# A change to a kernel

A Trainium2 kernel in raw Bass. Each change is traced through the code before it is run; then its result is given, and at the end why.

## The inputs

From the reference program:

~~~python
kernel_name = 'mk_seq_postln_d1_jaxref_r8_8f351b'
~~~

The reference program's inputs, by name, type and shape:

~~~text
L0_attn_x: float32 [8, 512, 128]
L0_attn_Wq: float32 [128, 1024]
L0_attn_Wk: float32 [128, 1024]
L0_attn_Wv: float32 [128, 1024]
L0_attn_Wo: float32 [1024, 128]
L0_attn_null_k: float32 [1, 16, 1, 64]
L0_attn_null_v: float32 [1, 16, 1, 64]
L0_attn_logit_scale: float32 [16]
L0_ffn_wg: float32 [32, 128]
L0_ffn_w1: float32 [32, 128, 128]
L0_ffn_w2: float32 [32, 128, 128]
L0_ffn_w3: float32 [32, 128, 128]
L0_ffn_sw1: float32 [128, 128]
L0_ffn_sw2: float32 [128, 128]
L0_ffn_sw3: float32 [128, 128]
~~~

## The kernel

This version passes the check below. Parts that the changes do not touch are left out, as marked.

~~~python
from contextlib import ExitStack
import concourse.bass as bass
from concourse import mybir
F32 = mybir.dt.float32
F16 = mybir.dt.float16
BF16 = mybir.dt.bfloat16
I32 = mybir.dt.int32
U32 = mybir.dt.uint32
ALU = mybir.AluOpType
ACT = mybir.ActivationFunctionType
AX = mybir.AxisListType.X
NB, T, C, H, D = 8, 512, 128, 16, 64
E, TOPK, NG = 32, 4, 8
N = NB * T
CAP = int(1.25 * N * TOPK / E)
NT = N // 128
ROW = 130
# ... lines 18 to 26 left out
PBUF = 3
# ... lines 28 to 32 left out
KQ_AT = (-11, -10, -10, -9)
# ... lines 34 to 38 left out
ND = 2
NE = E - ND
NA = 4
SHARED = -1
DENSE = ([(SHARED, b) for b in range(NB)] + [(d, b) for d in range(ND) for b in range(NB)]
         + [(ND + j, NB - 1) for j in range(NA)])
WEIGHTS = list(range(ND + NA))
SPLITS = [0, SHARED, *range(1, NA + ND)]
# ... lines 47 to 53 stand in the diff
NH = 16 * NB
SPARE_AT = 0
EARLY = ((("max", 1, 2), ("pair", 1), ("project qk",), ("high qk",), ("max", 0, 1), ("copy qk",), ("place",),
          ("place",), ("place",), ("project v",), ("max", 1, 1), ("copy v",), ("place",)),
# ... lines 58 to 78 left out
class Count:
    def __init__(self, sem):
        self.sem, self.n = sem, 0
    def up(self, by=1):
        self.n += by
        return (self.sem, self.n)
class Line:
    def __init__(self, e):
        self.e, self.met = e, {}
    def wait_ge(self, sem, value):
        if sem is not None and self.met.get(sem.num, 0) < value:
            self.met[sem.num] = value
            self.e.wait_ge(sem, value)
def bank_for(half=None):
    return 7 if half is None else 6 + half
def columns(name, q, half=None):
# ... lines 95 to 99 left out
def span(half=None):
    return (0, 4) if half is None else (2 * half, 2 * half + 2)
def last_of(half):
    return half[0] if half else 1
def plan(count):
    steps, marks = [], {}
# ... lines 106 to 111 left out
    def step(*what):
        steps.append(what)
    def mark(name, *key, by, n=1):
        marks[(name, *key)] = c[by].up(n)
# ... lines 116 to 231 left out
    def max_bank(n, part):
        base = mx_base[n // 2 * 2, part]
# ... lines 234 to 322 left out
    def finish(b, *half):
# ... lines 324 to 340 left out
        def dv(name, by="c_dv"):
            step(name, b, *half)
            mark(name, b, *half, by=by)
# ... lines 344 to 350 stand in the diff
                mark(f"{name} {h}", b, by="c_dv")
        part("stats", 0)
        yield
        part("stats", 1)
        yield
        dv("aggregate")
        yield
        if whole:
            step("deviation", b)
            mark("rs", b, by="c_pg")
        else:
            dv("epsilon")
# ... lines 363 to 389 left out
        for name in ("group max", "group top", "group drop", "masked", "top", "top index"):
            dv(name)
            yield
        dv("gate sum")
        dv("index float")
        yield
        dv("weight sum")
        part("one hot", 0)
        yield
        dv("weight eps")
        part("one hot", 1)
        yield
        dv("weight reciprocal")
        part("hot mask", 0)
# ... lines 404 to 409 stand in the diff
        mark("pos", b, *half, by="c_pm")
        yield from wait(7)
        if whole:
            step("place add", b)
# ... lines 414 to 419 stand in the diff
        part("pick", 1)
        yield
        dv("pick sum")
        yield
        dv("row")
        yield
        if whole:
            while left or ready:
                scatter()
# ... lines 429 to 434 stand in the diff
            for h in (0, 1):
                payload(h)
# ... lines 437 to 443 stand in the diff
        mark("yT", u, 0, by="c_pm")
        step("last copy", 0)
        mark("yc", u, 0, by="c_am")
# ... lines 447 to 451 left out
        step("first add")
        mark("xa", u, "first", by="c_dm")
        for half in (0, 1):
# ... lines 455 to 458 left out
        for half in (0, 1):
# ... lines 460 to 463 left out
        for half in (0, 1):
            step("last out", half)
            mark("wo", u, half, by="c_pm")
        for half in (0, 1):
# ... lines 468 to 508 left out
    def product(x_):
        ended = begun[:-1] if piece < len(DENSE) or len(begun) > 1 else begun[:]
# ... lines 511 to 519 left out
    def at(ms, fn, *args):
        todo.setdefault(ms, []).append((fn, args))
# ... lines 522 to 530 left out
    for u in range(4 * NB):
        o = 4 * u
        ahead = KQ_AT if u != 2 else (-11, -11, -10, -9)
# ... lines 534 to 680 left out
    halves = [finish(NB - 1, 0), finish(NB - 1, 1)]
    def upto(half, stage, part=None):
        key = (stage, NB - 1) if part else (stage, NB - 1, half)
        while key not in marks:
            next(halves[half])
    next(last)
    upto(0, "power")
    next(last)
    upto(1, "stats 1", True)
    upto(0, "normalize")
    upto(1, "power")
    while left:
# ... lines 693 to 702 stand in the diff
        left.extend((NB - 1, q, k) for q in range(*span(half)) for k in range(4))
        while left:
            scatter()
        if half == 0:
# ... lines 707 to 723 left out
    for x_ in range(1, NE):
# ... lines 725 to 727 left out
        if NA <= x_ + 3 < NE:
# ... lines 729 to 731 left out
        if x_ + 1 < NE:
            hidden(x_ + 1)
        if NA + 4 <= x_ + 4 < NE:
            step("load ring", x_ + 4)
        if x_ + 1 < NB:
            x1_in(x_ + 1)
        for k in forms[0:2] if x_ > 1 else ():
            step("form", k)
            forms.remove(k)
# ... lines 741 to 746 stand in the diff
    with ExitStack() as ctx:
        program(nc, ctx, x, Wq, Wk, Wv, Wo, null_k, null_v, logit_scale, wg, w1, w2, w3, sw1, sw2, sw3, out)
def program(nc, ctx, x, Wq, Wk, Wv, Wo, null_k, null_v, logit_scale, wg, w1, w2, w3, sw1, sw2, sw3, out):
    def sb(name, shape, dt):
        return ctx.enter_context(nc.sbuf_tensor(name, shape, dt))
    def sem(name):
        return ctx.enter_context(nc.semaphore(name))
    xe = nc.dram_tensor("xe_rows", (E * CAP, ROW), F32, kind="Internal").ap()
    y4 = nc.dram_tensor("y_rows", (N * TOPK, C), F32, kind="Internal").ap()
# ... lines 756 to 765 left out
    VL = sb("VL", [128, 2, 4, 4, 64], F16)
    PF = sb("PF", [128, PBUF, 1280], F32)
    PH = sb("PH", [128, PBUF, 1280], F16)
    PL = sb("PL", [128, PBUF, 1280], F16)
    Y = sb("Y", [128, 2, 4, 256], F32)
    R = sb("R", [128, 2, 128], F32)
    BIG = sb("BIG", [128, 2816], F32)
    YT = BIG[:, 0:1024].rearrange("p (a n) -> p a n", a=2)
    RT = sb("RT", [128, 512], F32)
# ... lines 775 to 782 left out
    WO = sb("WO", [128, 8, 128], F32)
# ... lines 784 to 786 left out
    X = sb("X", [128, 4, 128], F32)
    XR = sb("XR", [128, 4, 128], F32)
    XHL = sb("XHL", [128, 2, 1024], F16)
    X1 = sb("X1", [128, NT, 128], F32)
    X1T = sb("X1T", [128, 512], F32)
    PAY = sb("PAY", [128, 4, 4, ROW], F32)
    M0 = sb("M0", [128, 512], F32)
    JUNK = sb("JUNK", [128, 2, 512], F16)
    IDF = sb("IDF", [128, 128], F32)
# ... lines 796 to 808 left out
    XA = sb("XA", [128, 2, 4, 128], F32)
# ... lines 810 to 834 left out
    BASE = sb("BASE", [128, 2, 32], F32)
# ... lines 836 to 839 left out
    DF = sb("DF", [128, 4, 4], F32)
    DEST = sb("DEST", [128, 4, 4], I32)
    LS = sb("LS", [128, 3, 16], F32)
# ... lines 843 to 848 stand in the diff
    GA = sb("GA", [128, NA, 4], F32)
    PS = ctx.enter_context(nc.psum_tensor("PS", [128, 8, 512], F32))
    XH, XL = XHL[:, :, 0:512], XHL[:, :, 512:1024]
    XS = BIG[:, 1024:1536].bitcast(F16)
    STG16 = BIG[0:16, 2560:2816]
    spare = BIG[:, 2048:2560]
# ... lines 855 to 857 left out
    steps, marks, s = plan(lambda name: Count(sem(name)))
    def at(*key):
        if key in marks:
            return marks[key]
        assert key[1] < 0, key
        return None, 0
    s_zero, s_const, s_k2z, s_k2 = sem("s_zero"), sem("s_const"), sem("s_k2z"), sem("s_k2")
    s_pay0, s_fill, s_dz0, s_ls, s_ls8, s_wqs = (sem(n) for n in ("s_pay0", "s_fill", "s_dz0", "s_ls", "s_ls8", "s_wqs"))
    s_wh, s_wl = sem("s_wh"), sem("s_wl")
    l_wk, l_wq, l_ls, l_nc, l_wv, l_wo, l_wg, l_sw = (
        sem(n) for n in ("l_wk", "l_wq", "l_ls", "l_nc", "l_wv", "l_wo", "l_wg", "l_sw"))
    s_ve0, s_rs0 = sem("s_ve0"), sem("s_rs0")
    HIGH = {"k": 1, "q": 2, "v": 3}
# ... lines 871 to 884 stand in the diff
    x_b = x.rearrange("b (q p) c -> b p q c", p=128)
    def parts_of(name, b, half=None):
        if b < NB - 1:
            return ((name, b),)
        return tuple((name, b, h) for h in (0, 1) if half in (None, h))
    pay_rows = PAY[:, :, :, :].rearrange("p a b r -> p (a b) r")
    STG = X1[:, :, :].rearrange("p a b -> p (a b)")
    wq_f, wk_f, wv_f = STG[:, 0:1024], STG[:, 1024:2048], STG[:, 2048:3072]
    wqs, wqT = BIG[:, 0:1024], BIG[:, 1024:2048]
# ... lines 894 to 914 left out
    ph1, ph3, ph4, ph2 = flat(K1), flat(K2), flat(Q1), flat(Q2)
# ... lines 916 to 929 left out
    def words(t):
        return t.rearrange("p a n -> p (a n)").bitcast(F32) if len(t.shape) == 3 else t.bitcast(F32)
# ... lines 932 to 943 left out
    SETS = ([(three_of(ph4[:, 640 * j:640 * j + 384]), split_of(ph4[:, 640 * j + 384:640 * j + 640]), unit_done(LAST - 1))
# ... lines 945 to 951 left out
    SWS = JUNK[:, 0, :].rearrange("p (w n) -> p w n", w=2)
    PSF = PS[:, :, :].rearrange("p b n -> p (b n)")
    def out_of(k):
# ... lines 955 to 979 stand in the diff
            return EX[:, :, :]
        return PS[:, bank_for(*half), 64:128].rearrange("p (q e) -> p q e", e=32)
    def tensor(e):
# ... lines 983 to 994 left out
        def hidden(x_, tell):
            w.wait_ge(l_xt[x_ % 3], 16 * (x_ // 3 + 1))
            if x_ < NA:
                halves = SETS[x_][1]
                w.wait_ge(s_sh, SPLITS.index(x_) + 1)
                w.wait_ge(s_sl, SPLITS.index(x_) + 1)
            else:
                halves = EWS[(x_ - NA) % 4]
                w.wait_ge(s_wsh, x_ - NA + 1)
                w.wait_ge(s_wsl, x_ - NA + 1)
            w.wait_ge(s_sil, x_)
            w.wait_ge(s_hs, x_)
# ... lines 1007 to 1018 left out
        def product(x_, tell):
# ... lines 1020 to 1022 left out
            else:
                w2_x = EW[:, (x_ - NA) % 4, 2, :]
                w.wait_ge(l_w[(x_ - NA) % 4], 48 * ((x_ - NA) // 4 + 1))
            w.wait_ge(s_hs, x_ + 1)
            for tiles in (0, 1, 2, 3), (4,):
                w.wait_ge(s_oc, 5 * (x_ - 1) + tiles[-1] + 1)
# ... lines 1029 to 1065 left out
        for name, *a in steps:
# ... lines 1067 to 1145 left out
            elif name == "max pair":
                n, part, base, free = a
# ... lines 1148 to 1267 left out
            elif name == "last out":
# ... lines 1269 to 1272 left out
                w.wait_ge(*at("rc", NB - 1, half))
# ... lines 1274 to 1298 left out
            elif name == "places":
                b, *half, free = a
                bank, (q0, q1) = bank_for(*half), span(*half)
                w.wait_ge(s_const, 1)
# ... lines 1303 to 1305 left out
                if half:
                    w.wait_ge(*at("base", b - 1))
                    e.matmul(PS[:, bank, 128:192], IDF[:, :], BASE[:, b % 2, :].unsqueeze(1).broadcast_to((128, q1 - q0, 32)),
                             start=True, stop=False)
                for q in range(q0, q1):
                    for r in range(q + 1):
                        i = e.matmul(PS[:, bank, columns("places", q, *half)], LT[:, :] if r == q else ONES[:, :], MASK[:, r, :],
                                     start=(r == 0 and not half), stop=(r == q and (not half or q == q1 - 1)))
                if not half:
                    for r in range(q1):
                        i = e.matmul(PS[:, bank, 128:160], ONES[:, :], MASK[:, r, :], start=(r == 0), stop=(r == q1 - 1))
# ... lines 1317 to 1321 left out
            elif name == "dense up":
                dense_up(*a)
            elif name == "dense down":
# ... lines 1325 to 1345 stand in the diff
            w.wait_ge(*at("hidden", x_))
            w.wait_ge(s_hs, x_ - 1)
            if x_ == 0:
# ... lines 1349 to 1352 left out
        def outs(y_):
            w.wait_ge(s_gp, y_ + 1)
            w.wait_ge(s_ys[y_ % 4], 80 * (y_ // 4))
            if y_ == 0:
                w.wait_ge(*at("xh", NB - 1))
# ... lines 1358 to 1360 left out
            for k in range(5):
                e.activation(rows_of(y_)[:, k, :], out_of(k), ACT.Copy, scale=GATE[:, y_ % 8, k:k + 1]).then_inc(s_oc, 1)
# ... lines 1363 to 1379 left out
        def dense_silu(i):
            w.wait_ge(*at("dense up", i))
            w.wait_ge(s_dh, i - 1)
# ... lines 1383 to 1385 left out
        for name, *a in steps:
# ... lines 1387 to 1501 left out
            elif name == "x1 copy":
                b, *half = a
                q0, q1 = span(*half)
# ... lines 1505 to 1507 left out
                e.activation(X1T[:, t], PS[:, bank_for(*half), 256:512] if half else MISC, ACT.Copy).then_inc(s["c_am"], 1)
# ... lines 1509 to 1515 left out
            elif name == "payload":
                b, half = a
                w.wait_ge(*at("scat", b - 1, half))
                w.wait_ge(*at("filled", 0))
# ... lines 1520 to 1525 left out
            elif name == "x1 split":
# ... lines 1527 to 1530 left out
                w.wait_ge(l_xa[b - 3] if b >= 3 else None, 16)
                e.activation(X1S[:, b % 3, 0, :], X1[:, 4 * b:4 * b + 4, :].rearrange("p q c -> p (q c)"),
                             ACT.Copy).then_inc(s_xh, 1)
            elif name == "rows split":
# ... lines 1535 to 1539 left out
                e.activation(XS16[:, x_ % 2, 0, :].rearrange("p (k n) -> p k n", k=5), XE[:, x_ % 6, :, 0:128],
                             ACT.Copy).then_inc(s_rh, 1)
# ... lines 1542 to 1547 left out
            elif name == "outs":
                outs(*a)
            elif name == "dense silu":
                dense_silu(*a)
# ... lines 1552 to 1561 stand in the diff
        w = Line(e)
        n_ttr = 0
        wide = (128, 4, 32)
        g4 = lambda t: t.rearrange("p q (g i) -> p (q g) i", i=4)
        def chosen(b):
            return IFA[:, 4 * b:4 * b + 4, :]
        def logits(*half):
            return PS[:, bank_for(*half), 0:64 if half else 128].rearrange("p (q e) -> p q e", e=32)
        def hot_mask(q):
            with nc.allow_low_precision(reason="sums of four zeros and ones, at most 1"):
                return e.tensor_reduce(MASK[:, q, :], OH[:, q, :, :].rearrange("p k e -> p e k"), AX, ALU.add)
        def low_weights(x_):
            r = x_ - NA
# ... lines 1575 to 1579 left out
        def low_set(j):
            w.wait_ge(s_sh, SPLITS.index(j) + 1)
# ... lines 1582 to 1585 left out
        def times(x_):
# ... lines 1587 to 1592 left out
            e.tensor_tensor(HS[:, x_ % 2, :], PSF[:, 896:1536], SIL[:, x_ % 2, 0:640], ALU.mult).then_inc(s_hs, 1)
        def form_weights(k):
# ... lines 1595 to 1598 left out
            n0, number = (0, NE + d) if d < ND else (NT - 4, expert(d - ND))
            w.wait_ge(s_gw, k)
            e.scalar_tensor_tensor(out=KP[:, k % 2, n0:, :], in0=IFA[:, n0:, :], scalar=float(number), in1=KW[:, n0:, :],
                                   op0=ALU.is_equal, op1=ALU.mult).then_inc(s_kp, 1)
            w.wait_ge(s_kp, k + 1)
            e.tensor_reduce(gate_of(d, n0, NT), KP[:, k % 2, n0:, :], AX, ALU.add).then_inc(s_gw, 1)
        def dense_times(i):
            w.wait_ge(*at("dense up", i))
            w.wait_ge(s_dsil, i + 1)
            w.wait_ge(*at("dense down", i - 2))
            if i == 0:
# ... lines 1610 to 1617 stand in the diff
            for h in (0, 1):
# ... lines 1619 to 1625 stand in the diff
                return
            w.wait_ge(s_gw, WEIGHTS.index(d) + 1)
            for q in range(4):
                n = 4 * b + q
                r = e.scalar_tensor_tensor(out=X1[:, n, :], in0=PS[:, 7, q * 128:(q + 1) * 128], scalar=gate_of(d, n, n + 1),
                                           in1=X1[:, n, :], op0=ALU.mult, op1=ALU.add)
            r.then_inc(s_dacc, 1)
        for name, *a in steps:
            if name == "setup":
                e.memset(PAY[:, :, :, :], 0.0).then_inc(s_pay0, 1)
                w.wait_ge(s_pay0, 1)
                e.memset(pay_rows[:, :, 128:129].bitcast(I32), FAR).then_inc(s_fill, 1)
# ... lines 1638 to 1644 left out
                e.tensor_scalar(LS[:, 2, :], LS[:, 1, :], 0.125, None, ALU.mult).then_inc(s_ls8, 1)
# ... lines 1646 to 1648 left out
            elif name == "scale q":
                w.wait_ge(s_ls8, 1)
                w.wait_ge(l_wq, 16)
                e.tensor_tensor(wqs.rearrange("p (h d) -> p h d", h=16), wq_f.rearrange("p (h d) -> p h d", h=16),
                                LS[:, 2, :].unsqueeze(2).broadcast_to((128, 16, 64)), ALU.mult).then_inc(s_wqs, 1)
# ... lines 1654 to 1703 left out
            elif name == "max":
                n, part, base = a
# ... lines 1706 to 1812 left out
                e.tensor_scalar(VE[:, q], MV[:, q, 1], EPS, None, ALU.add).then_inc(s["c_dv"], 1)
            elif name == "logit max":
                b, *half = a
                q0, q1 = span(*half)
                w.wait_ge(*at("gate", b, *half))
                e.tensor_reduce(LMX[:, q0:q1], logits(*half), AX, ALU.max).then_inc(s["c_dm"], 1)
            elif name == "logit shift":
                b, *half = a
                q0, q1 = span(*half)
# ... lines 1822 to 1829 left out
                e.tensor_reduce(SM[:, q], powers(*half), AX, ALU.add).then_inc(s["c_dv"], 1)
# ... lines 1831 to 1834 left out
                e.tensor_reduce(GM[:, q, :].rearrange("p q g -> p (q g)"), g4(powers(*half)), AX, ALU.max).then_inc(s["c_dv"], 1)
# ... lines 1836 to 1841 left out
            elif name == "group drop":
                b, *half = a
                q0, q1 = span(*half)
# ... lines 1845 to 1847 left out
            elif name == "masked":
                b, *half = a
                q0, q1 = span(*half)
                drop = DROP[:, q0:q1, :].rearrange("p q g -> p (q g)").unsqueeze(2).broadcast_to((128, 8 * (q1 - q0), 4))
                w.wait_ge(*at("group drop", *a))
                e.tensor_tensor(g4(MS[:, q0:q1, :]), g4(powers(*half)), drop, ALU.subtract).then_inc(s["c_dv"], 1)
# ... lines 1854 to 1869 left out
                e.tensor_copy(chosen(b)[:, q, :], I8[:, q, 0:4]).then_inc(s["c_dv"], 1)
# ... lines 1871 to 1874 left out
                e.tensor_reduce(SW4[:, q], V8[:, q, 0:4], AX, ALU.add).then_inc(s["c_dv"], 1)
# ... lines 1876 to 1895 left out
            elif name in ("hot mask 0", "hot mask 1"):
                b, = a
                h = int(name[-1])
                w.wait_ge(*at("one hot 0" if b == NB - 1 and h == 0 else "one hot 1", b))
# ... lines 1900 to 1902 left out
                i.then_inc(s["c_dv"], 1)
            elif name == "place add":
                b, = a
                base, bank = BASE[:, b % 2, :], bank_for()
                w.wait_ge(*at("pos", b))
                w.wait_ge(*at("base", b - 1))
                e.tensor_tensor(POS[:, :, :], PS[:, bank, 0:128].rearrange("p (q e) -> p q e", e=32),
                                base.unsqueeze(1).broadcast_to((128, 4, 32)), ALU.add).then_inc(s["c_dm"], 1)
                e.tensor_tensor(BASE[:, (b + 1) % 2, :], PS[:, bank, 128:160], base, ALU.add).then_inc(s["c_dm"], 1)
            elif name in ("pick 0", "pick 1"):
                b, = a
                h = int(name[-1])
                w.wait_ge(*(at("pos", b, h) if b == NB - 1 else at("p", b)))
# ... lines 1916 to 1922 left out
                i.then_inc(s["c_dv"], 1)
            elif name == "pick sum":
# ... lines 1925 to 1927 left out
                e.tensor_reduce(PK[:, q, :].rearrange("p q k -> p (q k)"),
                                PO[:, q, :, :].rearrange("p q k e -> p (q k) e"), AX, ALU.add).then_inc(s["c_dv"], 1)
            elif name == "row":
                b, *half = a
                q = slice(*span(*half))
                w.wait_ge(*at("pick sum", *a))
                e.scalar_tensor_tensor(out=DF[:, q, :], in0=chosen(b)[:, q, :], scalar=float(CAP), in1=PK[:, q, :], op0=ALU.mult,
                                       op1=ALU.add)
                e.tensor_scalar(OV[:, q, :], PK[:, q, :], float(CAP), float(FAR), ALU.is_ge,
                                ALU.mult).then_inc(s["c_dv"], 1)
            elif name == "dest":
                b, *half = a
                q = slice(*span(*half))
                w.wait_ge(*at("row", *a))
                for h in half or (0, 1):
                    w.wait_ge(*at("scat", b - 1, h))
                w.wait_ge(*at("filled", 0))
                e.tensor_tensor(DEST[:, q, :], DF[:, q, :], OV[:, q, :], ALU.add).then_inc(s["c_dv"], 1)
            elif name == "payw":
                b, *half = a
                q0, q1 = span(*half)
                w.wait_ge(*at("weight reciprocal", *a))
                for h in half or (0, 1):
# ... lines 1951 to 1956 stand in the diff
                w.wait_ge(*at("pick sum", *a))
                w.wait_ge(*at("payw", *a))
                e.scalar_tensor_tensor(out=KW[:, 4 * b:4 * b + 4, :][:, q, :], in0=PK[:, q, :], scalar=float(CAP),
                                       in1=PAY[:, q, :, 129], op0=ALU.is_lt, op1=ALU.mult).then_inc(s["c_dv"], 1)
            elif name == "shift":
                b, half = a
                q = slice(*span(half))
                w.wait_ge(*at("power", *a))
                w.wait_ge(*at("normalize", b - 1))
                e.scalar_tensor_tensor(out=SH1[:, q], in0=MV[:, q, 0], scalar=-1.0, in1=RS[:, q], op0=ALU.mult,
                                       op1=ALU.mult).then_inc(s["c_ps"], 1)
            elif name == "x1 split":
# ... lines 1969 to 1972 left out
                w.wait_ge(l_xa[b - 3] if b >= 3 else None, 16)
                e.tensor_tensor(X1S[:, b % 3, 1, :], X1[:, 4 * b:4 * b + 4, :].rearrange("p q c -> p (q c)"),
                                X1S[:, b % 3, 0, :], ALU.subtract).then_inc(s_xl, 1)
            elif name == "rows split":
                x_, = a
                w.wait_ge(l_xe[x_ % 6], 16 * (x_ // 6 + 1))
                w.wait_ge(s_ys[x_ % 4], 80 * (x_ // 4 - 1) if x_ >= 8 else 0)
                e.tensor_copy(PLACE[:, x_ % 8, :], XE[:, x_ % 6, :, 128].bitcast(I32))
                e.tensor_copy(GATE[:, x_ % 8, :], XE[:, x_ % 6, :, 129]).then_inc(s_gp, 1)
                w.wait_ge(s_rh, x_ + 1)
                w.wait_ge(l_xt[(x_ - 2) % 3] if x_ >= 2 else None, 16 * ((x_ - 2) // 3 + 1))
                e.tensor_tensor(XS16[:, x_ % 2, 1, :].rearrange("p (k n) -> p k n", k=5), XE[:, x_ % 6, :, 0:128],
                                XS16[:, x_ % 2, 0, :].rearrange("p (k n) -> p k n", k=5), ALU.subtract).then_inc(s_rl, 1)
# ... lines 1986 to 1991 left out
            elif name == "form":
                form_weights(*a)
            elif name == "dense times":
# ... lines 1995 to 2016 stand in the diff
                w.wait_ge(s_add, i + 1)
                e.tensor_scalar(ve[:, 0:n], mv[:, 0:n, 1], EPS, None, ALU.add).then_inc(s_ve, 1)
            if i:
                n = parts[i - 1][2] - parts[i - 1][1]
                _, mv, _, rs, nb = stats((i - 1) % 3)
                w.wait_ge(s_rs, i)
                e.scalar_tensor_tensor(out=nb[:, 0:n], in0=mv[:, 0:n, 0], scalar=-1.0, in1=rs[:, 0:n], op0=ALU.mult,
                                       op1=ALU.mult).then_inc(s_nb, 1)
    def gpsimd(e):
        w = Line(e)
        last_xe, last_y4 = e.to_reg(NE * CAP - 1), e.to_reg(N * TOPK - 1)
        last_xe7 = e.to_reg((NE - NA) * CAP - 1)
        zeros = M0[:, 0:64].bitcast(F16)
        def spare_rows(k):
            kt = K2[:, k, :, :, :].rearrange("p b c (i d) -> p (b c i) d", d=128)
            qt = Q2[:, k, :, :, :].rearrange("p b c (i d) -> p (b c i) d", d=128)
            e.affine_select(out=kt, in_=SPK[:, :].unsqueeze(1).broadcast_to((128, 16, 128)), compare_op=ALU.is_ge, fill=0.0,
                            base=0, pattern=[[0, 16], [0, 128]], channel_multiplier=0)
            e.affine_select(out=qt, in_=zeros.unsqueeze(1).broadcast_to((128, 16, 128)), compare_op=ALU.is_ge, fill=-SPARE,
                            base=0, pattern=[[0, 16], [1, 128]], channel_multiplier=-1).then_inc(s_k2, 1)
        def weigh(i):
            n = parts[i][2] - parts[i][1]
            _, _, ve, rs, _ = stats(i % 3)
            w.wait_ge(s_ve, i + 1)
            e.tensor_tensor(rs[:, 0:n], ve[:, 0:n], MHALF[:, 0:n], ALU.pow).then_inc(s_rs, 1)
        for name, *a in steps:
            if name == "setup":
# ... lines 2044 to 2048 left out
                for t, v in ((IDF, 1.0), (ID16, 1.0), (IDB, 1.0), (SPK, SPARE)):
                    i = e.affine_select(out=t[:, :], in_=t[:, :], compare_op=ALU.not_equal, fill=v, base=0,
                                        pattern=[[-1, 128]], channel_multiplier=1)
                i.then_inc(s_k2z, 1)
                e.affine_select(out=M0[:, 384:512], in_=M0[:, 384:512], compare_op=ALU.is_ge, fill=NEG, base=0,
                                pattern=[[-1, 128]], channel_multiplier=1)
                e.affine_select(out=LATER[:, :], in_=LATER[:, :], compare_op=ALU.is_ge, fill=NEG, base=0,
                                pattern=[[1, 128]], channel_multiplier=-1)
# ... lines 2057 to 2062 stand in the diff
                                pattern=[[0, 128]], channel_multiplier=1).then_inc(s_k2z, 1)
                w.wait_ge(s_k2z, 2)
                for k in range(3):
                    spare_rows(k)
# ... lines 2067 to 2075 left out
            elif name == "max null":
# ... lines 2077 to 2079 left out
                e.tensor_tensor(NMD[:, u % 2, :, :], negated(u), null_of(u), ALU.add).then_inc(s["c_nm"], 1)
            elif name == "shares":
# ... lines 2082 to 2085 left out
                e.tensor_tensor(ratios(b)[:, :, 4 * g:4 * g + 4].rearrange("p q (pp ab) -> p q pp ab", pp=2),
                                RD[:, u % 2, :, :].rearrange("p (pp ab) q -> p q pp ab", pp=2),
                                PN[:, u % 3, :, :].rearrange("p q (ab pp) -> p q pp ab", ab=2),
                                ALU.mult).then_inc(s["c_sh"], 1)
            elif name == "low p":
# ... lines 2091 to 2095 left out
                e.tensor_tensor(PL[:, n % PBUF, :], PF[:, n % PBUF, :], PH[:, n % PBUF, :], ALU.subtract).then_inc(s["c_lp"], 1)
            elif name == "deviation":
# ... lines 2098 to 2100 left out
                e.tensor_scalar(VE[:, :], MV[:, :, 1], EPS, None, ALU.add).then_inc(s_ve0, 1)
                w.wait_ge(s_ve0, 2 * b + 1)
                e.tensor_tensor(RS[:, :], VE[:, :], MHALF[:, :], ALU.pow).then_inc(s_rs0, 1)
                e.tensor_scalar(NME[:, :], MV[:, :, 0], -1.0, None, ALU.mult).then_inc(s_ve0, 1)
                w.wait_ge(s_rs0, b + 1)
                w.wait_ge(s_ve0, 2 * b + 2)
                e.tensor_tensor(SH1[:, :], NME[:, :], RS[:, :], ALU.mult).then_inc(s["c_pg"], 1)
            elif name == "power":
                b, half = a
                q = slice(*span(half))
# ... lines 2111 to 2124 stand in the diff
                w.wait_ge(*at("payw", b, q // 2))
                w.wait_ge(*at("payx", b, q // 2))
                w.wait_ge(*at("payi", b, q // 2))
                w.wait_ge(*at("filled", 0))
                e.indirect_dma_start(
                    out=xe[:, :] if b < NB - 1 else xe[0:(NE - NA) * CAP, :],
                    out_offset=bass.IndirectOffsetOnAxis(ap=DEST[:, q, k:k + 1], axis=0),
                    in_=PAY[:, q, k, :], in_offset=None, bounds_check=last_xe if b < NB - 1 else last_xe7,
                    oob_is_err=False).then_inc(s[("c_sc0", "c_sc")[q // 2]], 16)
            elif name == "rows out":
                x_, k = a
                w.wait_ge(s_oc, 5 * x_ + k + 1)
                w.wait_ge(s_gp, x_ + 1)
                w.wait_ge(*at("filled", 0))
                e.indirect_dma_start(
# ... lines 2140 to 2154 stand in the diff
        def rest_k(u):
            w.wait_ge(s_k2, u + 1)
            w.wait_ge(*at("cp", u, "k", 0))
            w.wait_ge(*at("cp", u, "k", 1))
# ... lines 2159 to 2174 left out
        def load_rows(x_):
# ... lines 2176 to 2178 left out
            w.wait_ge(*at("scat", b, 0))
            w.wait_ge(*at("scat", b, 1))
            if x_ >= 6:
                w.wait_ge(s_rh, x_ - 5)
                w.wait_ge(s_rl, x_ - 5)
                w.wait_ge(s_gp, x_ - 5)
            e.dma_start(XE[:, x_ % 6, :, :], xe_e[expert(x_)]).then_inc(l_xe[x_ % 6], 16)
        for name, *a in steps:
            if name == "load x":
                b, = a
                w.wait_ge(*at("xsl" if b > 1 else "xT_pe", b - 1))
                e.dma_start(X[:, :, :], x_b[b]).then_inc(s["c_x"], 16)
            elif name == "setup":
# ... lines 2192 to 2198 left out
                e.dma_start(WO[:, :, :], Wo.rearrange("(k p) n -> p k n", p=128)).then_inc(l_wo, 16)
# ... lines 2200 to 2202 left out
            elif name == "x move":
# ... lines 2204 to 2207 left out
                e.dma_start_transpose(XHL[:, b % 2, :].rearrange("p (j r) -> p j r", j=8), XS[:, :]).then_inc(s["c_xd"], 16)
# ... lines 2209 to 2241 left out
            elif name in ("copy qk", "bare qk") and a[2] == 1:
# ... lines 2243 to 2255 left out
                w.wait_ge(*at("st", 4 * (u - 4) + 3, 2))
# ... lines 2257 to 2264 left out
            elif name == "max row":
# ... lines 2266 to 2268 left out
                w.wait_ge(*at("st", 4 * (u - 4) + 3, 2))
# ... lines 2270 to 2277 left out
            elif name == "x1 split":
# ... lines 2279 to 2283 left out
                e.dma_start_transpose(X1TA[:, b, :, :].rearrange("p w (q r) -> p (w q) r", r=128),
                                      X1S[:, b % 3, :, :].rearrange("p w n -> p (w n)")).then_inc(l_xa[b], 16)
            elif name == "rows split":
                x_, = a
                w.wait_ge(s_rh, x_ + 1)
                w.wait_ge(s_rl, x_ + 1)
# ... lines 2290 to 2293 left out
            elif name == "load set":
# ... lines 2295 to 2297 left out
                for m, src in enumerate((w1, w3, w2)):
                    e.dma_start(SETS[j][0][:, m, :], src[expert(j) if j < NA else NE + j - NA]).then_inc(l_set[j], 16)
            elif name == "load ring":
# ... lines 2301 to 2313 stand in the diff
        for i in range(len(parts)):
            w.wait_ge(s_out[i], 16)
    block = ctx.enter_context(nc.Block())
# ... lines 2317 to 2349 left out
~~~

## The check

Each version is built for the chip and then run in the instruction-level simulator with its race detector on. The run must end, and the outputs must be finite and agree with the reference within bounds. A version can fail by a data race, a semaphore race, a deadlock, NaN or inf, wrong values, a read of memory that it has not written, or a refusal by the build. The simulator fills memory that was never written with NaN and refuses most reads of bytes that still belong to an earlier tile.

## Change 1, to the kernel above

~~~diff
--- before.py
+++ after.py
@@ -47,7 +47,7 @@
 def set_of(d):
     return d if d == SHARED else NA + d if d < ND else d - ND
 def expert(x_):
-    return NE - NA + x_ if x_ < NA else x_ - NA
+    return NE - 1 - x_
 def before_in_batch(i):
     return max((k + 1 for k in range(i) if DENSE[k][1] == DENSE[i][1]), default=0)
 PAUSES = (26, 12, 4, 9, 3, 5, 5, 7)
@@ -344,7 +344,6 @@
         def payload(h):
             step("payload", b, h)
             mark("payx", b, h, by="c_aj")
-            mark("payi", b, h, by="c_pg")
         def part(name, h):
             if whole or half == (h,):
                 step(f"{name} {h}", b)
@@ -404,6 +403,7 @@
         yield
         part("hot mask", 1)
         yield
+        dv("ahead")
         yield from wait(6)
         yield from bank()
         step("places", b, *half, free if whole else ())
@@ -414,6 +414,7 @@
             mark("p", b, by="c_dm")
             mark("base", b, by="c_dm")
             unlock(("base", b))
+        dv("ahead sum")
         yield
         part("pick", 0)
         yield
@@ -429,6 +430,7 @@
         dv("dest")
         dv("payw")
         yield
+        dv("payi")
         dv("kept")
         yield
         if whole:
@@ -437,7 +439,8 @@
                 yield
             ready.append(b)
             for h in (0, 1):
-                marks["dest", b, h], marks["payw", b, h] = marks["dest", b], marks["payw", b]
+                for name in ("dest", "payw", "payi"):
+                    marks[name, b, h] = marks[name, b]
     def last_unit():
         b, u = NB - 1, 4 * NB - 1
         step("last turn", 0, pj_free[0])
@@ -693,10 +696,10 @@
         scatter()
     upto(0, "x1t")
     upto(1, "normalize")
-    upto(0, "payi")
+    upto(0, "payx")
     upto(1, "x1t")
     upto(0, "hot mask 0", True)
-    upto(1, "payi")
+    upto(1, "payx")
     for half, gen in enumerate(halves):
         for _ in gen:
             pass
@@ -741,6 +744,13 @@
         for j in splits[0:1]:
             step("set split", j)
         splits = splits[1:]
+        if x_ == NE - 2:
+            for b in range(NB - 1):
+                step("share add", 0, b)
+    step("share add", 0, NB - 1)
+    for k in (1, 2):
+        for b in range(NB):
+            step("share add", k, b)
     assert piece == len(DENSE) and not begun and not forms and not splits
     return steps, marks, {name: x.sem for name, x in c.items()}
 def build(nc, x, Wq, Wk, Wv, Wo, null_k, null_v, logit_scale, wg, w1, w2, w3, sw1, sw2, sw3, out):
@@ -843,6 +853,9 @@
     SB2 = sb("SB2", [128, 3, 44], F32)
     KW = sb("KW", [128, NT, 4], F32)
     KP = sb("KP", [128, 2, NT, 4], F32)
+    TOK = sb("TOK", [128, NT], F32)
+    AH = sb("AH", [128, 4, 4, 4], BF16)
+    AHS = sb("AHS", [128, 4, 4], F32)
     GATE = sb("GATE", [128, 8, 5], F32)
     PLACE = sb("PLACE", [128, 8, 5], I32)
     GW = sb("GW", [128, ND, NT], F32)
@@ -871,14 +884,15 @@
     l_xt, s_rh, s_rl, s_xh, s_xl = [sem(f"l_xt{i}") for i in range(3)], sem("s_rh"), sem("s_rl"), sem("s_xh"), sem("s_xl")
     l_w, l_xe = [sem(f"l_w{i}") for i in range(4)], [sem(f"l_xe{i}") for i in range(6)]
     s_gp = sem("s_gp")
-    l_xa, l_y4 = [sem(f"l_xa{i}") for i in range(NB)], [sem(f"l_y4{i}") for i in range(NB + 1)]
+    l_xa = [sem(f"l_xa{i}") for i in range(NB)]
+    l_y4 = [sem(f"l_y4{i}") for i in range(NB)]
     s_ys, s_out = [sem(f"s_ys{i}") for i in range(4)], [sem(f"s_out{i}") for i in range(NB + 1)]
     s_wsh, s_wsl, s_sil, s_hs, s_oc = (
         sem(n) for n in ("s_wsh", "s_wsl", "s_sil", "s_hs", "s_oc"))
     s_sh, s_sl = sem("s_sh"), sem("s_sl")
     l_set = [sem(f"l_set{j}") for j in range(NA + ND)]
-    s_pair, s_add, s_ve, s_rs, s_nb, s_x2 = (sem(n) for n in ("s_pair", "s_add", "s_ve", "s_rs", "s_nb", "s_x2"))
-    s_acc, s_xy = sem("s_acc"), sem("s_xy")
+    s_add, s_ve, s_rs, s_nb, s_x2 = (sem(n) for n in ("s_add", "s_ve", "s_rs", "s_nb", "s_x2"))
+    s_acc, s_xy, s_share = sem("s_acc"), sem("s_xy"), sem("s_share")
     s_kp, s_gw = sem("s_kp"), sem("s_gw")
     s_dsil, s_dh, s_dacc = (sem(n) for n in ("s_dsil", "s_dh", "s_dacc"))
     LAST = 4 * NB - 1
@@ -955,25 +969,35 @@
         return PS[:, 3 + k // 4, 128 * (k % 4):128 * (k % 4) + 128]
     def gate_of(d, n0, n1):
         return GW[:, d, n0:n1] if d < ND else GA[:, d - ND, n0 - NT + 4:n1 - NT + 4]
-    BUF = [t[:, h:h + 2048] for t in (ph3, ph2, ph4, ph1) for h in (0, 2048)]
-    ACC = PF[:, :, 0:1024].rearrange("p s (a n) -> p s a n", a=2)
-    y4_b = y4.rearrange("(b p f) c -> b p (f c)", b=NB, p=128)
-    out_b = out.rearrange("b (q p) c -> b p q c", p=128)
+    def words_of(t, n):
+        return [t[:, o:o + 512] for o in range(0, n, 512)]
     def flat32(t, n):
         return t[:, :, :].rearrange("p a b -> p (a b)").bitcast(F32)[:, 0:n]
-    ot = (flat32(PH, 1536), BIG[:, 0:2560])
+    def flat_of(t):
+        return t[:, :, :].rearrange("p a b -> p (a b)")
+    EARLIER = (words_of(flat_of(PF), 2560) + words_of(flat32(PH, 1536), 1536)
+               + words_of(PAY[:, :, :, :].rearrange("p a b r -> p (a b r)"), 2048) + words_of(words(XHL[:, :, :]), 1024)
+               + words_of(VL[:, :, :, :, :].rearrange("p a b c d -> p (a b c d)").bitcast(F32), 1024)
+               + words_of(flat_of(WO), 1024) + words_of(XA[:, :, :, :].rearrange("p a b c -> p (a b c)"), 1024)
+               + [flat_of(X), flat_of(XR), X1T[:, :], RT[:, :]])
+    FINAL = words_of(ph2, 4096)
+    y4_s = y4.rearrange("(k b p f) c -> k b p (f c)", k=TOPK, b=NB, p=128)
+    out_b = out.rearrange("b (q p) c -> b p q c", p=128)
+    BANK = (0, 1, 2, 5, 6, 7, 3, 4)
+    def landed(k, b):
+        return (l_y4[b], 8 * k + 8) if k % 2 else (l_xa[b], 8 * k + 32)
+    def share_of(k, b):
+        return EARLIER[NB * k + b] if k < TOPK - 1 else FINAL[b]
+    def sum_of(i):
+        b, q0, q1 = parts[i]
+        return PS[:, BANK[b], 128 * q0:128 * q1].rearrange("p (q c) -> p q c", c=128)
     def result_of(i):
-        t, k = (ot[0], i % 8) if i % 8 < 3 else (ot[1], i % 8 - 3)
-        return t[:, 512 * k:512 * k + 512].rearrange("p (q c) -> p q c", q=4)
-    PR = flat32(PL, 1536).rearrange("p (s q c) -> p s q c", s=3, q=4)
+        b, q0, q1 = parts[i]
+        return ph1[:, 512 * b + 128 * q0:512 * b + 128 * q1].rearrange("p (q c) -> p q c", c=128)
     def stats(k3):
         t = SB2[:, k3, :]
         return (t[:, 0:24].rearrange("p (q s) -> p q s", q=4), t[:, 24:32].rearrange("p (q s) -> p q s", q=4),
                 t[:, 32:36], t[:, 36:40], t[:, 40:44])
-    def sums_of(b, i):
-        return ACC[:, b % 3, i, :].rearrange("p (q c) -> p q c", q=4)
-    def y_of(b):
-        return BUF[b].rearrange("p (q k c) -> p q k c", q=4, k=4)
     parts = [(b, 0, 4) for b in range(NB - 1)] + [(NB - 1, 0, 2), (NB - 1, 2, 4)]
     def powers(*half):
         if not half:
@@ -1325,21 +1349,24 @@
                 dense_down(*a)
         def begin(i):
             b, q0, q1 = parts[i]
-            w.wait_ge(s_oc, 5 * NE)
-            w.wait_ge(s_hs, NE)
-            w.wait_ge(s_dacc, len(DENSE))
-            w.wait_ge(s_acc, 2 * (i - 8) + 1)
-            e.matmul(PS[:, i % 8, 0:128 * (q1 - q0)], IDF[:, :],
+            if b == 0:
+                w.wait_ge(s_hs, NE)
+            elif b == 3:
+                w.wait_ge(s_dh, len(DENSE))
+                w.wait_ge(s_dacc, len(DENSE))
+            elif b == 6:
+                w.wait_ge(s_oc, 5 * NE)
+            w.wait_ge(s_share, NB * (TOPK - 2) + b + 1)
+            e.matmul(PS[:, BANK[b], 128 * q0:128 * q1], IDF[:, :],
                      X1[:, 4 * b + q0:4 * b + q1, :].rearrange("p q c -> p (q c)"), start=True, stop=False)
-        for i in range(8):
+        for i in range(NB):
             begin(i)
         for i, (b, q0, q1) in enumerate(parts):
-            part = PS[:, i % 8, 0:128 * (q1 - q0)].rearrange("p (q c) -> p q c", c=128)
-            w.wait_ge(l_y4[i], 16)
-            e.matmul(part, IDF[:, :], y_of(b)[:, q0:q1, 0, :], start=False, stop=False)
-            e.matmul(part, IDF[:, :], y_of(b)[:, q0:q1, 1, :], start=False, stop=True).then_inc(s_xy, 1)
-            if i == 3:
-                begin(8)
+            if i >= NB:
+                begin(i)
+            w.wait_ge(*landed(TOPK - 1, b))
+            t = slice(128 * q0, 128 * q1)
+            e.matmul(PS[:, BANK[b], t], IDF[:, :], share_of(TOPK - 1, b)[:, t], start=False, stop=True).then_inc(s_xy, 1)
     def scalar(e):
         w = Line(e)
         def silu(x_):
@@ -1552,10 +1579,8 @@
         for i, (b, q0, q1) in enumerate(parts):
             _, _, _, rs, nb = stats(i % 3)
             w.wait_ge(s_nb, i + 1)
-            if i >= 8:
-                w.wait_ge(s_out[i - 8], 16)
             for q in range(q1 - q0):
-                r = e.activation(result_of(i)[:, q, :], sums_of(i, 0)[:, q, :], ACT.Identity,
+                r = e.activation(result_of(i)[:, q, :], sum_of(i)[:, q, :], ACT.Identity,
                                  bias=nb[:, q:q + 1], scale=rs[:, q:q + 1])
             r.then_inc(s_x2, 1)
     def vector(e):
@@ -1610,8 +1635,8 @@
                 for key in unit_done(LAST):
                     w.wait_ge(*at(*key))
             e.tensor_tensor(DH[:, i % 2, :], PS[:, 6, :], DSIL[:, i % 2, :], ALU.mult).then_inc(s_dh, 1)
-        def before_in_batch(i):
-            return max((k + 1 for k in range(i) if DENSE[k][1] == DENSE[i][1]), default=0)
+        def before_in_batch(i, b):
+            return max((k + 1 for k in range(i) if DENSE[k][1] == b), default=0)
         def dense_add(i):
             d, b = DENSE[i]
             w.wait_ge(*at("dense down", i))
@@ -1619,7 +1644,7 @@
                 w.wait_ge(*at("payx", b, h))
             for key in parts_of("xT1", b):
                 w.wait_ge(*at(*key))
-            w.wait_ge(s_dacc, before_in_batch(i))
+            w.wait_ge(s_dacc, before_in_batch(i, b))
             if d == SHARED:
                 x1b = X1[:, 4 * b:4 * b + 4, :].rearrange("p q c -> p (q c)")
                 e.tensor_tensor(x1b, PS[:, 7, :], x1b, ALU.add).then_inc(s_dacc, 1)
@@ -1951,6 +1976,31 @@
                     w.wait_ge(*at("scat", b - 1, h))
                 e.tensor_tensor(PAY[:, q0:q1, :, 129], V8[:, q0:q1, 0:4], RW[:, q0:q1].unsqueeze(2).broadcast_to((128, q1 - q0, 4)),
                                 ALU.mult).then_inc(s["c_dv"], 1)
+            elif name == "ahead":
+                b, *half = a
+                q0, q1 = span(*half)
+                w.wait_ge(*(at("index float", b, *half)))
+                wide4 = (128, q1 - q0, 4, 4)
+                wide4 = (128, q1 - q0, 4, 4)
+                e.tensor_tensor(AH[:, q0:q1, :, :], chosen(b)[:, q0:q1, :].unsqueeze(3).broadcast_to(wide4),
+                                chosen(b)[:, q0:q1, :].unsqueeze(2).broadcast_to(wide4), ALU.is_lt).then_inc(s["c_dv"], 1)
+            elif name == "ahead sum":
+                b, *half = a
+                q = slice(*span(*half))
+                w.wait_ge(*at("ahead", *a))
+                e.tensor_reduce(AHS[:, q, :].rearrange("p q k -> p (q k)"),
+                                AH[:, q, :, :].rearrange("p q k e -> p (q k) e"), AX, ALU.add).then_inc(s["c_dv"], 1)
+            elif name == "payi":
+                b, *half = a
+                q0, q1 = span(*half)
+                w.wait_ge(*at("ahead sum", *a))
+                for h in half or (0, 1):
+                    w.wait_ge(*at("scat", b - 1, h))
+                w.wait_ge(*at("filled", 0))
+                w.wait_ge(s_const, 1)
+                e.scalar_tensor_tensor(out=PAY[:, q0:q1, :, 128].bitcast(I32), in0=AHS[:, q0:q1, :], scalar=float(N),
+                                       in1=TOK[:, 4 * b + q0:4 * b + q1].unsqueeze(2).broadcast_to((128, q1 - q0, 4)),
+                                       op0=ALU.mult, op1=ALU.add).then_inc(s["c_dv"], 1)
             elif name == "kept":
                 b, *half = a
                 q = slice(*span(*half))
@@ -1995,22 +2045,25 @@
                 dense_times(*a)
             elif name == "dense add":
                 dense_add(*a)
+            elif name == "share add":
+                k, b = a
+                w.wait_ge(*landed(k, b))
+                w.wait_ge(s_dacc, before_in_batch(len(DENSE), b))
+                w.wait_ge(s_share, NB * (k - 1) + b + 1)
+                x1b = X1[:, 4 * b:4 * b + 4, :].rearrange("p q c -> p (q c)")
+                e.tensor_tensor(x1b, x1b, share_of(k, b), ALU.add).then_inc(s_share, 1)
         for i in range(len(parts) + 1):
             if i < len(parts):
                 b, q0, q1 = parts[i]
                 n = q1 - q0
                 st, mv, ve, _, _ = stats(i % 3)
                 w.wait_ge(s_xy, i + 1)
-                w.wait_ge(s_pair, i + 1)
                 w.wait_ge(s_x2, i - 2)
-                e.tensor_tensor(sums_of(i, 0)[:, 0:n, :], PS[:, i % 8, 0:128 * n].rearrange("p (q c) -> p q c", c=128),
-                                PR[:, i % 3, 0:n, :], ALU.add).then_inc(s_acc, 1)
-                w.wait_ge(s_acc, 2 * i + 1)
                 w.wait_ge(s_nb, i - 2)
                 for q in range(n):
-                    r = e.bn_stats(st[:, q, :], sums_of(i, 0)[:, q, :])
+                    r = e.bn_stats(st[:, q, :], sum_of(i)[:, q, :])
                 r.then_inc(s_acc, 1)
-                w.wait_ge(s_acc, 2 * i + 2)
+                w.wait_ge(s_acc, i + 1)
                 for q in range(n):
                     r = e.bn_aggr(mv[:, q, :], st[:, q, :])
                 r.then_inc(s_add, 1)
@@ -2057,6 +2110,8 @@
                 e.affine_select(out=LT[:, :], in_=LT[:, :], compare_op=ALU.is_gt, fill=0.0, base=0,
                                 pattern=[[1, 128]], channel_multiplier=-1)
                 e.iota(IO32[:, :], pattern=[[1, 32]], base=0, channel_multiplier=0,
+                       allow_small_or_imprecise_dtypes=True)
+                e.iota(TOK[:, :], pattern=[[T, NB], [1, 4]], base=0, channel_multiplier=4,
                        allow_small_or_imprecise_dtypes=True).then_inc(s_const, 1)
                 w.wait_ge(s_k2z, 1)
                 e.affine_select(out=SPK[:, :], in_=SPK[:, :], compare_op=ALU.not_equal, fill=1.0, base=-64,
@@ -2111,14 +2166,6 @@
                 w.wait_ge(*at("epsilon", *a))
                 w.wait_ge(*at("normalize", b - 1))
                 e.tensor_tensor(RS[:, q], VE[:, q], MHALF[:, q], ALU.pow).then_inc(s["c_pg"], 1)
-            elif name == "payload":
-                b, half = a
-                w.wait_ge(*at("scat", b - 1, half))
-                w.wait_ge(*at("filled", 0))
-                for q in (2 * half, 2 * half + 1):
-                    i = e.iota(PAY[:, q, :, 128:129].bitcast(I32), pattern=[[1, 4], [0, 1]], base=b * 2048 + 4 * q,
-                               channel_multiplier=16)
-                i.then_inc(s["c_pg"], 1)
             elif name == "scatter":
                 b, q, k = a
                 w.wait_ge(*at("dest", b, q // 2))
@@ -2140,15 +2187,8 @@
                     out=y4[:, :], out_offset=bass.IndirectOffsetOnAxis(ap=PLACE[:, x_ % 8, k:k + 1], axis=0),
                     in_=rows_of(x_)[:, k, :], in_offset=None, bounds_check=last_y4,
                     oob_is_err=False).then_inc(s_ys[x_ % 4], 16)
-        for i, (b, q0, q1) in enumerate(parts):
-            w.wait_ge(l_y4[i], 16)
-            w.wait_ge(s_acc, 2 * (i - 3) + 1)
-            w.wait_ge(s_hs, NE)
-            e.tensor_tensor(PR[:, i % 3, 0:q1 - q0, :], y_of(b)[:, q0:q1, 2, :], y_of(b)[:, q0:q1, 3, :],
-                            ALU.add).then_inc(s_pair, 1)
-            if i:
-                weigh(i - 1)
-        weigh(len(parts) - 1)
+        for i in range(len(parts)):
+            weigh(i)
     def sync(e):
         w = Line(e)
         A, B = slice(0, 64), slice(64, 128)
@@ -2301,13 +2341,20 @@
                 load_ring(*a)
             elif name == "load rows":
                 load_rows(*a)
-        for i, (b, q0, q1) in enumerate(parts):
-            for k in range(4):
-                w.wait_ge(s_ys[k], 80 * len(range(k, NE, 4)))
-            w.wait_ge(s_oc, 5 * NE)
-            w.wait_ge(s_dacc, len(DENSE))
-            f = slice(512 * q0, 512 * q1)
-            e.dma_start(BUF[b][:, f], y4_b[b][:, f]).then_inc(l_y4[i], 16)
+        for k in range(TOPK):
+            ended = NE - TOPK + 1 + k
+            if k == 0:
+                for b in range(NB):
+                    w.wait_ge(l_xa[b], 16)
+            if k == TOPK - 1:
+                w.wait_ge(s_rh, NE)
+                w.wait_ge(s_rl, NE)
+                w.wait_ge(s_gp, NE)
+            for j in range(4):
+                w.wait_ge(s_ys[j], 80 * len(range(j, ended, 4)))
+            for b in range(NB):
+                w.wait_ge(*(landed(k - 2, b) if k > 1 else (None, 0)))
+                e.dma_start(share_of(k, b), y4_s[k, b]).then_inc(landed(k, b)[0], 16)
         for i, (b, q0, q1) in enumerate(parts):
             w.wait_ge(s_x2, i + 1)
             e.dma_start(out_b[b][:, q0:q1, :], result_of(i)[:, 0:q1 - q0, :]).then_inc(s_out[i], 16)
~~~

### Trace

1. Hunks in order.
- `expert(x_)` becomes `NE - 1 - x_`.
- The plan gets "ahead", "ahead sum" and a `c_dv` "payi". The GpSimd "payi" and its `c_pg` mark go.
- The per-half marks cover "payi", and `upto` uses "payx".
- "share add" steps are added at x_ = 28 and after the loop.
- `TOK`, `AH`, `AHS` are added in SBUF. `l_y4` shrinks to 8, `s_pair` goes and `s_share` comes.
- `BUF`, `ACC`, `PR` and `ot` are replaced by `EARLIER`, `FINAL`, `BANK`, `landed`, `sum_of` and `result_of`.
- The TensorE tail, ScalarE tail, VectorE handlers and tail, `TOK` iota, GpSimd tail and sync loads are rewritten.

2. Expert order. x_ = 0..3 gives 29, 28, 27, 26; x_ = 4 gives 25; x_ = 29 gives 0. The first NA are still 26..29, which the last batch drops with `last_xe7`. `form_weights` and "load set" use `expert`, so they follow it. The body of `load_ring` is left out.

3. Row numbers. "ahead" compares `c_k < c_e`, so AHS counts larger chosen experts: rank 0 is the largest index. The row is `AHS*4096 + 512b + 4p + q`, at most 16383, exact in fp32. `TOK` has `pattern=[[T, NB], [1, 4]]`, multiplier 4, matching `(k b p f)` with f = q. XE's word 128 is read back as I32, and the int32 view is what "payi" writes. Values agree.

4. When is share k complete? Four distinct experts: rank 0 is at least 3, so it is written by x_ = 26, that is 27 experts; `ended` for k = 0 is 27. For k = 3 it is 30. Every row belonging to share k is awaited through `s_ys`. Rows of dense or dropped choices rest on the fill of y4, whose lines are left out.

5. "payi" ordering. It waits for "ahead sum", both scatters of b-1, "filled" and `s_const`; the iota carrying `s_const` now follows TOK. "scatter" waits `at("payi", b, q // 2)`, and the marks exist for both halves and whole batches. AH and AHS are reused only on VectorE; the read-after-write pairs have waits, and in the next batch the waits for "index float" and "ahead" cover the earlier reads. The removed `c_pg` increment went with its mark, so that count stays consistent.

6. Semaphore values. `landed`: k = 0 gives l_xa 32, k = 1 l_y4 16, k = 2 l_xa 48, k = 3 l_y4 32. Sync waits for l_xa at 16 before k = 0 and for `landed(k - 2, b)` before the next use, so two DMAs never share a count in flight. `s_share` rises 1..24 in order; share add (1, 0) waits 1, (2, 7) waits 16, and `begin(0)` waits 17. The mapping holds.

7. Deadlock? Share add (0, 0) on VectorE comes after iteration 28. Sync reaches the k = 0 load after its own steps, needing the row splits for x_ = 29 from VectorE. `hidden(29)` stands in iteration 28 above the added steps and needs them, so they come earlier. Rows out to x_ = 26 needs earlier VectorE work only. The last dense add for batch 6 is piece 22 of 28; its exact place is left out, but batch 7 alone is postponed. No cycle is seen.

8. Space of the shares. 5 + 3 + 4 + 2 + 2 + 2 + 2 + 4 = 24 buffers of 512 words, each within its tensor (PAY 2080 words, PH 1920). Aliases of these in the expert phase are in left-out lines. `FINAL` is loaded after `s_rh`, `s_rl` and `s_gp` reach NE.

9. DRAM: does the early read of y4 meet an unordered write? For k = 0 sync issues `e.dma_start(share_of(k, b), y4_s[k, b])` after 27 experts. Meanwhile "rows out" for x_ = 27, 28, 29 runs with `out=y4[:, :]`, the whole tensor, and nothing orders those with the load. By actual index the bytes differ: experts 2, 1, 0 have rank at least 1, 2, 3. A checker that goes by the declared range would see an overlap of rows 0..4095. The xe scatter declares `xe[0:(NE - NA) * CAP, :]` for the last batch, a narrowing that has no counterpart here. This remains possible, depending on how the range is judged.

10. PSUM in the tail. `begin(0..7)` use banks 0, 1, 2, 5, 6, 7, 3, 4. Banks 0-2 are freed by `s_hs` 30, banks 5-7 by `s_dh` and `s_dacc`, banks 3-4 by `s_oc` 150. Part 0 to part 6 each own a bank.

11. Parts 7 and 8 are (7, 0, 2) and (7, 2, 4), both in `BANK[7]` = 4: columns 0:256 and 256:512. Is part 8's start ordered behind the reads of part 7? Trace TensorE: i = 7 waits `landed(3, 7)`, issues its matmul and raises `s_xy` to 8. At i = 8 `begin(8)` runs; b = 7 takes none of the three branches, and `s_share` 24 was met by begin(7). The matmul with `start=True` is issued at once into bank 4, and the second matmul's `landed(3, 7)` is already met.

VectorE meanwhile waits `s_xy` 8 and runs `e.bn_stats(st[:, q, :], sum_of(i)[:, q, :])` on bank 4, columns 0:256. No wait holds TensorE for `s_acc` 8. The old code had bank `i % 8` = 0 for part 8 and `w.wait_ge(s_acc, 2 * (i - 8) + 1)`; both are gone.

The Trainium skill's PSUM page states that a TensorE write and a VectorE read on the same bank and quadrant collide even at disjoint columns, and the hardware does not arbitrate. Both accesses cover all 128 partitions.

12. Values in that bank: `start=True` clears bits, not data, and part 7 is already complete, so sums survive. ScalarE's read of part 7 needs `s_nb` 8, raised after `bn_stats` of part 8 has finished, itself behind `s_xy` 9; that read is ordered. Only VectorE's statistics of part 7 against part 8's two matmuls are not.

13. Results go to `ph1` after all eight begins, hence after `s_oc` 150 and all `s_ys`; each part has its own columns, so the removed `s_out` wait closes. `SB2` slots keep their waits `s_x2` and `s_nb` at i - 2.

14. Weighing. Arithmetic, ranks and counts close. Two orderings do not: bank 4 between `bn_stats` of part 7 and the matmuls of part 8, with no wait at all, and the whole-y4 indirect writes beside the early loads, which depends on how ranges are taken. Either is expected to be reported as unordered access before values are compared. The forecast is a data race, with the remaining doubt that only touched bytes are checked.

Verdict before the run: it fails with a data race (chance of passing: 36 in 100).

### Result

The version failed with a data race.

~~~text
PsumBankConflict: PSUM bank conflict (core 0): DVE READ(PS) and the earlier PE WRITE(PS) both use PSUM bank 4, partitions 0-31, and nothing orders them: the earlier instruction is PE instruction #8853 and engine DVE is only synchronized with PE instructions through #8851.
Prior Instruction I-10874 :  PE Matmult out=[dt.float32@PS_set+2304:[[4096, 128], [1, 256]]] in=[dt.float32@Q2_set+3840:[[4096, 128], [1, 256]], dt.float32@IDF_set:[[128, 128], [1, 128]]] start_tensor_calc=False stop_tensor_calc=True tile_size=(128, 128) tile_position=(0, 0)  update:S[s_xy]++1
Current Instruction I-18157 : DVE BNStats wait:S[s_nb]>=5 out=[dt.float32@SB2_set+44:[[132, 128], [1, 6]]] in=[dt.float32@PS_set+2048:[[4096, 128], [1, 128]]] 
~~~

## Trying a fix

Step 11 found it: I-18157 is part 7's BNStats (SB2_set+44, PS_set+2048), I-10874 part 8's closing matmul (PS_set+2304, PE #8853). `s_xy` 8 covers only #8851. All eight banks are taken, so TensorE must await `s_acc` 8 before `begin(8)`.

~~~diff
--- before.py
+++ after.py
@@ -1364,4 +1364,5 @@
         for i, (b, q0, q1) in enumerate(parts):
             if i >= NB:
+                w.wait_ge(s_acc, i)
                 begin(i)
             w.wait_ge(*landed(TOPK - 1, b))
~~~

`s_acc` now rises once per part, so 8 means part 7's statistics are read; VectorE needs only `s_xy` 8 for that, already raised, so no cycle forms. The ninth increment follows `s_xy` 9 and hence the wait. ScalarE's read of part 7 stays behind `s_nb` 8. Part 8's `start=True` clears bits, not part 7's data. What remains is a hidden fault: the whole-`y4` overlap of step 9, or wrong values. Passing is likely. Chance of passing: 82 in 100.

The patched version passed the check.

The run confirms that holding `begin(8)` until `s_acc` 8 ends the conflict; the patched version was not run on a chip. It cures the fault and gives up overlap between part 8's matmuls and part 7's statistics. "TensorE must await" overstates it: bank 0 is reusable once part 0 is read. Nor does VectorE need "only `s_xy` 8": it also waits for `s_x2` and `s_nb` at 5. Both were met without a cycle.

## Why change 1 failed

The deciding rule is the Trainium skill's PSUM page: a TensorE write and a VectorE read in one bank and quadrant collide even at disjoint columns. Before the change part 8 had bank `i % 8` = 0, and `w.wait_ge(s_acc, 2 * (i - 8) + 1)`, that is `s_acc` 1, followed VectorE's read of part 0 there. A chip would be harmed if they overlap: status 1004 and mostly wrong reads (overlap not run).

The trace in hindsight. Step 11 decided it, naming the bank, the columns, both engines and the missing wait. Step 12 correctly limits the fault to part 7's statistics.

Step 5 has two false phrases. "the iota carrying `s_const` now follows TOK": the `TOK` iota itself carries `s_const`. "both scatters of b-1": `for h in half or (0, 1)` waits for one scatter, its own half's, in the halved last batch.

The suspicion of step 9, whole-`y4` indirect writes beside the early share loads, stays in the patched version, whose one added line leaves it alone. The checker did not object there. By index the rows differ, since experts 2, 1, 0 have ranks of at least 1, 2, 3.

Steps 2, 4, 7 and 8 rest partly on left-out lines.

To carry over. When a change makes PSUM the place where results stay until they are read, list for each work item its bank, its last reader and the wait before the next write to that bank. Disjoint columns do not lift the need for order: in one bank and quadrant, accesses by any two of TensorE, VectorE and ScalarE must be kept apart, two reads included.
